# A change to a kernel

A Trainium2 kernel in raw Bass. Each change is traced through the code before it is run; then its result is given, and at the end why.

## The inputs

From the reference program:

~~~python
kernel_name = 'mk_xattn_ffn_d2_seqx_r8_b73f66'
~~~

The reference program's inputs, by name, type and shape:

~~~text
x: float32 [4, 512, 128]
ctx_1024: float32 [4, 154, 128]
mask_Bx1x1xS2_ik0: int32 [4, 1, 1, 154]
L0_xattn_ln1_w: float32 [128]
L0_xattn_ln1_b: float32 [128]
L0_xattn_ln2_w: float32 [128]
L0_xattn_ln2_b: float32 [128]
L0_xattn_Wq: float32 [128, 1024]
L0_xattn_Wkv: float32 [128, 2048]
L0_xattn_Wo: float32 [1024, 128]
L0_ffn_Wr: float32 [128, 8]
L0_ffn_br: float32 [8]
L0_ffn_Wd: float32 [8, 128, 16]
L0_ffn_bd: float32 [8, 16]
L0_ffn_Wu: float32 [8, 16, 128]
L0_ffn_bu: float32 [8, 128]
L1_xattn_Wq: float32 [128, 128]
L1_xattn_bq: float32 [128]
L1_xattn_Wk: float32 [128, 128]
L1_xattn_bk: float32 [128]
L1_xattn_Wv: float32 [128, 128]
L1_xattn_bv: float32 [128]
L1_xattn_Wo: float32 [128, 128]
L1_xattn_bo: float32 [128]
L1_ffn_router_w: float32 [128, 8]
L1_ffn_w1: float32 [8, 128, 352]
L1_ffn_v1: float32 [8, 128, 352]
L1_ffn_w2: float32 [8, 352, 128]
L1_ffn_bias: float32 [128]
~~~

## The kernel

This version passes the check below. Parts that the changes do not touch are left out, as marked.

~~~python
from contextlib import ExitStack
import numpy as np
import concourse.bass as bass
from concourse import mybir
F32 = mybir.dt.float32
F32R = mybir.dt.float32r
BF16 = mybir.dt.bfloat16
I32 = mybir.dt.int32
ALU = mybir.AluOpType
ACT = mybir.ActivationFunctionType
AX = mybir.AxisListType
P = 128
B, S, D = 4, 512, 128
C = 154
CT = C - P
TOK = B * S
NT = TOK // P
QT = S // P
H0, DH0 = 16, 64
PAIRS = H0 // 2
KV0 = C + S
NK = -(-KV0 // P)
KT = NK - 1
KTAIL = KV0 - KT * P
TAIL = KT * P
KC, KO, KH = 334, 332, 333
KW = TAIL + 32
KX = TAIL + 64
E = 8
R = 16
F = 352
H1, DH1 = 16, 8
G1 = 4
F_TILES = [(j * P, min(P, F - j * P)) for j in range(-(-F // P))]
NF = len(F_TILES)
EPS = 1e-5
NEG = -1.0e9
UNITS0 = PAIRS * B
STEPS = UNITS0 * QT
UNITS = 2 * B
LN = QT + 2
N_FIRST = 5
N_PARAMS = 12
GH = 4
UNITS1 = B * GH
TAILS = G1 * CT
def constants():
    p = np.arange(P)
    ident = np.eye(P, dtype=np.float32)
# ... lines 50 to 66 left out
C_IDENT, C_DIM, C_EXP, C_SEL, C_GROUP = 0, P, 2 * P, 2 * P + E, 3 * P + E
C_LOW, C_FIXED, C_PLACE = C_GROUP + G1, C_GROUP + G1 + 2, C_GROUP + G1 + 4
C_ALL = C_PLACE + P
def rounds_of(s):
    u, n = divmod(s, QT)
    if u + 1 >= UNITS0:
        return None
    return [("q", u + 1, 0), ("k", u + 1, 0), ("k", u + 1, 1), ("v", u + 1, 0)][n]
def side_of(s):
    u, n = divmod(s, QT)
    b, i = divmod(u, PAIRS)
    if n == QT - 1:
        return ("vt", u + 1, 0) if u + 1 < UNITS0 else None
    if b > 0 and (i, n) in ((1, 1), (1, 2), (2, 0), (2, 1)):
        return "wo", b - 1, ((1, 1), (1, 2), (2, 0), (2, 1)).index((i, n))
    if b + 1 < B and (i, n) == (3, 0):
        return "xt", b + 1, 0
    return None
def build(nc, a, out):
    with ExitStack() as ctx:
        def sb(name, shape, dt=F32):
            return ctx.enter_context(nc.sbuf_tensor(name, shape, dt))
        def sem(name):
            return ctx.enter_context(nc.semaphore(name))
        ps = ctx.enter_context(nc.psum_tensor("ps", [P, 8, 512], F32))
        flat_ps = ps[:].rearrange("p b k -> p (b k)")
        consts = sb("consts", [P, C_ALL])
        ident = consts[:, C_IDENT:C_IDENT + P]
# ... lines 95 to 106 left out
        sd = sb("sd", [P, B * LN])
        rstd = sb("rstd", [P, B * LN])
        ctxT = sb("ctxT", [P, B, C])
        kvc = sb("kvc", [P, B, C])
        cols = sb("cols", [P, 5])
        rows = sb("rows", [P, 2, D])
        wd = sb("wd", [P, E, R])
# ... lines 114 to 119 left out
        wo0 = sb("wo0", [P, PAIRS, D])
        ws = sb("ws", [P, PAIRS, 2, 3, P], F32R)
        kvf = sb("kvf", [P, KX])
        kvh = sb("kvh", [P, 2, KX], F32R)
        kvl = sb("kvl", [P, 2, KX], F32R)
        qk = sb("qk", [P, 2, 2, S + KV0 + 2], F32R)
        qh, ql = qk[:, 0, :, 0:S], qk[:, 1, :, 0:S]
        kh, kl = qk[:, 0, :, S:S + KV0], qk[:, 1, :, S:S + KV0]
        v0 = sb("v0", [P, 3, NK, P])
        v_own = sb("v_own", [DH0, P])
        prob = sb("prob", [P, 3, 2, KV0])
        prob_tail = sb("prob_tail", [P, 3, DH0])
        nmax = sb("nmax", [P, 3, 2])
        den = sb("den", [P, 3, 2])
        rdn = sb("rdn", [P, 3, 2])
        pT = sb("pT", [P, 2, 2 * KT + 2, S])
        inv = sb("inv", [P, 3, P])
        big = sb("big", [P, 2, PAIRS, S])
        lg = sb("lg", [P, NT, E])
        gate = sb("gate", [P, NT, E])
        g2 = sb("g2", [P, NT, E])
        eq = sb("eq", [P, NT, E])
        hot = sb("hot", [P, NT, E])
        wgt = sb("wgt", [P, NT, E])
        red = sb("red", [P, NT])
        wsum = sb("wsum", [P, NT])
        flat_big = pT[:].rearrange("p s k q -> p (s k q)")
        used = {"n": 0}
        def carve(*shape):
            n = int(np.prod(shape))
            v = flat_big[:, used["n"]:used["n"] + n]
            used["n"] += n
            names = "abcd"[:len(shape)]
            if len(shape) == 1:
                return v
            return v.rearrange(f"p ({' '.join(names)}) -> p {' '.join(names)}", **dict(zip(names, shape)))
        used["n"] = (2 * KT + 2) * S
        ctx_in = carve(B, 2, D)
        ctxn = carve(B, 2, D)
        mask_r = carve(B, C).bitcast(I32)
        valid_r = carve(B, C)
        wraw = big[:, 1, :, 0:3 * P].rearrange("p j (k m) -> p j k m", k=3)
        used["n"] = 0
        probm = carve(2, G1, S)
        probt = carve(2, S)
        vm = carve(GH, D)
        vt = carve(GH, D)
# ... lines 167 to 193 left out
        mask_i = sb("mask_i", [P, B], I32)
        mask_t = sb("mask_t", [P, B], I32)
        wT = flat_big[0:E, 0:TOK]
        flat_big0 = big[:, 0, :, :].rearrange("p j q -> p (j q)")
        xnT = flat_big0[:, 0:TOK]
        acc = flat_big0[:, TOK:2 * TOK].rearrange("p (t d) -> p t d", t=NT)
        hidden = flat_big[:, TOK:2 * TOK]
        used["n"] = 0
        gg = carve(NF, S)
# ... lines 203 to 208 left out
        wcol = sb("wcol", [P, 2, NT])
        names = """x_first x_rest ctx_loaded first_params params_loaded mask_loaded w_loaded
            expert_even expert_odd dve_step pool_step var_ready sd_ready lat_ready
            ct_done ct_act ct_dve xt0_done kvf_ready kv_split ws_split
            pr_done side_done wo_added q_lo k_lo hi_done v_act v_dve
            s_done m_done e_done r_done n_done t0_done t1_done t2_done ev0 ev1 ev2 pv_done o_done
            wo_last x1_done ln_ready xt_done xnT_done logits_done logit_ready gate_exp hT_done h_gelu
# ... lines 216 to 223 left out
        from_one = {"act": ["gelu_done"],
                    "dve": ["x3_done", "o1_done", "h_done", "acc_done"]}
        def link(eng, ins):
            dve_n[0] += 1
            ins.then_inc(s["dve_step"], 1)
            eng.wait_ge(s["dve_step"], dve_n[0])
        pr_no = {("q", 0, 0): 0, ("k", 0, 0): 1, ("k", 0, 1): 2, ("v", 0, 0): 3}
        side_no = {("vt", 0, 0): 0}
        for step in range(STEPS):
            if rounds_of(step) is not None:
                pr_no[rounds_of(step)] = len(pr_no)
            if side_of(step) is not None:
                side_no[side_of(step)] = len(side_no)
        pr_order, side_order = list(pr_no), list(side_no)
        def wait_taken(eng, kind, w, c):
            name, n = {"q": ("q_lo", w + 1), "k": ("k_lo", 2 * w + c + 1), "v": ("v_act", w + 1), "vt": ("v_dve", w + 1),
                       "wo": ("wo_added", QT * w + c + 1), "xt": ("kvf_ready", w + 1)}[kind]
            eng.wait_ge(s[name], n)
        def scores_view(h):
            return flat_ps[:, 1024 * h:1024 * h + 1026].rearrange("p (c k) -> p c k", c=2)[:, :, 0:KH]
        T0, T1, PVB, PR = 4, 5, 6, 7
        CN, CI = [T1, 0, 2, T0], [PVB, 1, 3, PVB]
        block = ctx.enter_context(nc.Block())
        @block.sync
        def _(sp):
            m = a["mask_Bx1x1xS2_ik0"].rearrange("b o u c -> (b o u) c")
            xs = a["x"].rearrange("b (t p) d -> p (b t) d", p=P)
            c = a["ctx_1024"]
            sp.dma_start(x[:, 0:QT, :], xs[:, 0:QT, :]).then_inc(s["x_first"], 16)
            sp.dma_start(ctx_in[:, :, 0, :], c[:, 0:P, :].rearrange("b p d -> p b d")).then_inc(s["ctx_loaded"], 16)
            sp.dma_start(ctx_in[0:CT, :, 1, :], c[:, P:C, :].rearrange("b p d -> p b d")).then_inc(s["ctx_loaded"], 16)
            params = [(consts[:], a["shape_consts"])]
            for n, name in enumerate(["L0_xattn_ln1_w", "L0_xattn_ln1_b", "L0_xattn_ln2_w", "L0_xattn_ln2_b",
                                      "L0_ffn_bd"]):
                src = a[name] if len(a[name].shape) == 1 else a[name].rearrange("e r -> (e r)")
                params.append((cols[:, n:n + 1], src.rearrange("(p o) -> p o", o=1)))
            for n, name in enumerate(["L1_xattn_bo", "L1_ffn_bias"]):
                params.append((rows[:, n, :], a[name].partition_broadcast(P)))
            params.append((wd[:], a["L0_ffn_Wd"].rearrange("e d r -> d e r")))
            params.append((wu[:], a["L0_ffn_Wu"].rearrange("e r d -> (e r) d")))
            params.append((wr0[:], a["L0_ffn_Wr"]))
            params.append((wr1[:], a["L1_ffn_router_w"]))
            params.append((br[:], a["L0_ffn_br"].partition_broadcast(P)))
            params.append((bu[:], a["L0_ffn_bu"]))
            params.append((wo1[:], a["L1_xattn_Wo"]))
            params.append((b_slots[:], a["b_slots"]))
            params.append((wo0[:], a["L0_xattn_Wo"].rearrange("(j p) d -> p j d", p=P)))
            for dst, src in params[:N_FIRST]:
                sp.dma_start(dst, src).then_inc(s["first_params"], 16)
            assert len(params) == N_FIRST + N_PARAMS
            sp.dma_start(x[:, QT:NT, :], xs[:, QT:NT, :]).then_inc(s["x_rest"], 16)
            sp.dma_start(mask_r, m.rearrange("b c -> (b c)").partition_broadcast(P)
                         .rearrange("p (b c) -> p b c", b=B)).then_inc(s["mask_loaded"], 16)
            sp.dma_start(mask_i[:], a["mask_by_key"][0:P, :]).then_inc(s["mask_loaded"], 16)
            sp.wait_ge(s["pool_step"], 1)
            for g in range(G1):
                sp.dma_start(mask_t[CT * g:CT * (g + 1), :], a["mask_by_key"][P:C, :]).then_inc(s["mask_loaded"], 16)
            for dst, src in params[N_FIRST:]:
                sp.dma_start(dst, src).then_inc(s["params_loaded"], 16)
            w1, v1, w2 = a["L1_ffn_w1"], a["L1_ffn_v1"], a["L1_ffn_w2"]
            def load_expert(e, par, name):
                sp.dma_start(we1[:, par, 0, :], w1[bass.ds(e, 1), :, :].rearrange("e d f -> d (e f)")).then_inc(s[name], 16)
                sp.dma_start(we1[:, par, 1, :], v1[bass.ds(e, 1), :, :].rearrange("e d f -> d (e f)")).then_inc(s[name], 16)
                for j, (f0, fn) in enumerate(F_TILES):
                    sp.dma_start(we2[0:fn, par, j, :],
                                 w2[bass.ds(e, 1), f0:f0 + fn, :].rearrange("e f d -> f (e d)")).then_inc(s[name], 16)
            sp.wait_ge(s["wo_last"], QT)
            for dst, src in ((wq1, a["Wq_slots"]), (wk1, a["Wk_slots"]), (wv1h, a["Wv_heads"]),
                             (tails, a["tail_consts"].rearrange("p (h m) -> p h m", h=GH + 1)),
                             (bv1, a["bv_heads"].partition_broadcast(P).rearrange("p (h m) -> p h m", h=GH))):
                sp.dma_start(dst, src).then_inc(s["second_loaded"], 16)
            load_expert(0, 0, "expert_even")
            load_expert(1, 1, "expert_odd")
            with sp.Fori(1, E // 2) as it:
                sp.wait_ge(s["down_done"], it * (2 * B) - B)
                load_expert(it * 2, 0, "expert_even")
                sp.wait_ge(s["down_done"], it * (2 * B))
                load_expert(it * 2 + 1, 1, "expert_odd")
            o = out.rearrange("b (t p) d -> p (b t) d", p=P)
            for c in range(B):
                sp.wait_ge(s["acc_done"], 1 + (E - 1) * B + c + 1)
                sp.dma_start(o[:, QT * c:QT * (c + 1), :], acc[:, QT * c:QT * (c + 1), :]).then_inc(s["out_stored"], 16)
            sp.wait_ge(s["out_stored"], 16 * B)
        @block.tensor
        def _(pe):
            mm = nc.tensor.matmul
            tr = nc.tensor.transpose
            def context_transposes(b):
                if b == B - 1:
                    pe.wait_ge(s["kvf_ready"], 1)
                    pe.wait_ge(s["ct_act"], 1)
                for src, bank in ((ctxn, CN[b]), (ctx_in, CI[b])):
                    tr(ps[:, bank, 0:P], src[:, b, 0, :], ident)
                    last = tr(ps[:, bank, P:C], src[0:CT, b, 1, :], ident[0:CT, 0:CT])
                last.then_inc(s["ct_done"], 1)
            def three_pass(o, w_high, w_low, x_high, x_low):
                mm(o, w_high, x_high, start=True, stop=False)
                mm(o, w_high, x_low, start=False, stop=False)
                return mm(o, w_low, x_high, start=False, stop=True)
            def projection(kind, w, c):
                b, pair = divmod(w, PAIRS)
                n = pr_no[kind, w, c]
                if n > 0:
                    wait_taken(pe, *pr_order[n - 1])
                if pair == 0 and kind == "q":
                    pe.wait_ge(s["kv_split"], 2 * b + 2)
                if b == 0 and kind == "q":
                    pe.wait_ge(s["ws_split"], 3 * pair + 3)
                xh, xl = kvh[:, b % 2, :], kvl[:, b % 2, :]
                if kind == "q":
                    last = three_pass(ps[:, PR, :], ws[:, pair, 0, 0, :], ws[:, pair, 1, 0, :], xh[:, C:KV0], xl[:, C:KV0])
                elif kind == "k":
                    k = slice(0, KC) if c == 0 else slice(KC, KV0)
                    last = three_pass(ps[:, PR, 0:k.stop - k.start], ws[:, pair, 0, 1, :], ws[:, pair, 1, 1, :],
                                      xh[:, k], xl[:, k])
                else:
                    for t in range(QT):
                        k = slice(t * P, (t + 1) * P)
                        last = three_pass(ps[:, PR, k], xh[:, k], xl[:, k], ws[:, pair, 0, 2, :], ws[:, pair, 1, 2, :])
                last.then_inc(s["pr_done"], 1)
            def side(kind, w, c):
                n = side_no[kind, w, c]
                if n > 0:
                    wait_taken(pe, *side_order[n - 1])
                if kind == "vt":
                    b, pair = divmod(w, PAIRS)
                    xh, xl = kvh[:, b % 2, :], kvl[:, b % 2, :]
                    k, kx = slice(QT * P, TAIL), slice(TAIL, KX)
                    wh, wl = ws[:, pair, 0, 2, :], ws[:, pair, 1, 2, :]
                    three_pass(ps[:, T1, 0:P], xh[:, k], xl[:, k], wh, wl)
                    last = three_pass(ps[0:DH0, T1, P:2 * P], xh[:, kx], xl[:, kx], wh, wl)
                elif kind == "wo":
                    if c == 0:
                        pe.wait_ge(s["params_loaded"], 16 * N_PARAMS)
                    pe.wait_ge(s["o_done"], PAIRS * (w + 1))
                    for j in range(PAIRS):
                        last = mm(ps[:, T1, 0:P], big[:, w % 2, j, c * P:(c + 1) * P], wo0[:, j, :],
                                  start=(j == 0), stop=(j == PAIRS - 1))
                else:
                    for t in range(QT):
                        last = tr(ps[:, T1, t * P:(t + 1) * P], xn[:, QT * w + t, :], ident)
                last.then_inc(s["side_done"], 1)
            def scores(t):
                u, n = divmod(t, QT)
                if n == 0:
                    pe.wait_ge(s["q_lo"], u + 1)
                    pe.wait_ge(s["k_lo"], 2 * u + 2)
                if t == 0:
                    pe.wait_ge(s["ct_dve"], B)
                    pe.wait_ge(s["ct_act"], B)
                q = slice(n * P, (n + 1) * P)
                for i, (qs, ks) in enumerate(((qh, kh), (ql, kh), (qh, kl))):
                    for c in range(2):
# ... lines 377 to 384 left out
            def turn_four(t, h):
                pe.wait_ge(s["e_done"], 2 * t + h + 1)
                if h == 0 and t > 0:
                    pe.wait_ge(s["ev2"], t)
                if h == 1 and t > 0:
                    pe.wait_ge(s["ev1"], t)
                for k in range(QT):
                    last = tr(ps[:, T0 + h, k * P:(k + 1) * P], prob[:, t % 3, h, k * P:(k + 1) * P], ident)
                last.then_inc(s["t1_done" if h else "t0_done"], 1)
            def turn_rest(t):
# ... lines 395 to 398 left out
                tr(ps[0:DH0, T0, 2 * P:3 * P], prob_tail[:, t % 3, :], ident)
                tr(ps[:, T0, 3 * P:4 * P], inv[:, t % 3, :], ident).then_inc(s["t2_done"], 1)
            def pv(u, part):
                if part == 0:
                    pe.wait_ge(s["ev0"], QT * u + QT)
                    pe.wait_ge(s["ev1"], QT * u + QT)
                    pe.wait_ge(s["v_act"], u + 1)
                    pe.wait_ge(s["v_dve"], u + 1)
                    if u > 0:
                        pe.wait_ge(s["o_done"], u)
                if part == 2:
                    pe.wait_ge(s["ev2"], QT * u + QT)
                for k in ((0, 1), (2,), (3, 4), (5,))[part]:
                    for h in range(2):
                        i = QT * h + k if k < QT else (2 * QT + h if k == QT else 2 * KT)
                        last = mm(ps[DH0 * h:DH0 * h + DH0, PVB, :], v0[:, u % 3, k, DH0 * h:DH0 * h + DH0],
                                  pT[:, u % 2, i, :], start=(k == 0), stop=(k == KT))
                if part == 3:
                    last.then_inc(s["pv_done"], 1)
            pe.wait_ge(s["first_params"], 16 * N_FIRST)
            pe.wait_ge(s["lat_ready"], 1)
            for t in range(QT):
                last = tr(ps[:, T0, t * P:(t + 1) * P], xn[:, t, :], ident)
            last.then_inc(s["xt0_done"], 1)
            context_transposes(0)
            projection("q", 0, 0)
            projection("k", 0, 0)
            projection("k", 0, 1)
            pe.wait_ge(s["lat_ready"], 2)
            for b in range(1, B):
                context_transposes(b)
            projection("v", 0, 0)
            pe.wait_ge(s["ct_dve"], 1)
            pe.wait_ge(s["ct_act"], 1)
            side("vt", 0, 0)
            for t in range(STEPS + QT + 1):
                if t < STEPS:
                    scores(t)
# ... lines 437 to 443 left out
                    pv((t - 1) // QT - 1, (t - 1) % QT)
                if 1 <= t <= STEPS:
                    turn_four(t - 1, 0)
                    if t == 1:
                        wait_taken(pe, "vt", 0, 0)
                    if side_of(t - 1) is not None:
                        wait_taken(pe, *side_of(t - 1))
                    turn_four(t - 1, 1)
                if t < STEPS and rounds_of(t) is not None:
                    projection(*rounds_of(t))
            pe.wait_ge(s["o_done"], UNITS0)
            for t in range(QT):
                for j in range(PAIRS):
                    last = mm(ps[:, t, 0:P], big[:, (B - 1) % 2, j, t * P:(t + 1) * P], wo0[:, j, :],
                              start=(j == 0), stop=(j == PAIRS - 1))
                last.then_inc(s["wo_last"], 1)
            def transpose_xn(stage, c):
                pe.wait_ge(s["ln_ready"], B * stage + c + 1)
                for t in range(QT):
                    last = nc.tensor.transpose(ps[:, 4 + c, t * P:(t + 1) * P], xn[:, QT * c + t, :], ident)
                last.then_inc(s["xt_done"], 1)
# ... lines 465 to 673 left out
        def _(act):
            cp = nc.scalar.copy
            af = nc.scalar.activation
            for n, name in enumerate(["L0_xattn_Wq", "L0_xattn_Wkv", "L0_xattn_Wkv"]):
                src = a[name][:, H0 * DH0 * (n // 2):H0 * DH0 * (n // 2 + 1)].rearrange("d (j m) -> d j m", j=PAIRS)
                act.dma_start(wraw[:, :, n, :], src).then_inc(s["w_loaded"], 16)
            for n in from_one["act"]:
                act.sem_inc(s[n], 1)
            root_n = [0]
            def roots(first=0, past=NT):
                root_n[0] += 1
                act.wait_ge(s["var_ready"], root_n[0])
                af(sd[:, first:past], mv[:, first:past, 1], ACT.Sqrt).then_inc(s["sd_ready"], 1)
            def context(b):
                act.wait_ge(s["ct_done"], b + 1)
                cp(ctxT[:, b, :], ps[:, CI[b], 0:C]).then_inc(s["ct_act"], 1)
            def high(kind, w, c):
                act.wait_ge(s["pr_done"], pr_no[kind, w, c] + 1)
                if kind == "q":
                    cp(qh[:, w % 2, :], ps[:, PR, :]).then_inc(s["hi_done"], 1)
                elif kind == "k":
                    k = slice(0, KC) if c == 0 else slice(KC, KV0)
                    cp(kh[:, w % 2, k], ps[:, PR, 0:k.stop - k.start]).then_inc(s["hi_done"], 1)
                else:
                    cp(v0[:, w % 3, 0:QT, :], ps[:, PR, :].rearrange("p (t m) -> p t m", t=QT)).then_inc(s["v_act"], 1)
            def exps(t, h):
                act.wait_ge(s["m_done"], 2 * t + h + 1)
                if t > 2 and h == 0:
# ... lines 702 to 704 left out
            def keep_four(t):
# ... lines 706 to 709 left out
                cp(pT[:, u % 2, 0:QT, n * P:(n + 1) * P],
                   ps[:, T0, :].rearrange("p (k q) -> p k q", k=QT)).then_inc(s["ev0"], 1)
            def keep_rest(t):
                u, n = divmod(t, QT)
                act.wait_ge(s["t2_done"], t + 1)
                cp(pT[:, u % 2, 2 * QT:2 * KT + 2, n * P:(n + 1) * P],
                   ps[:, T0, :].rearrange("p (k q) -> p k q", k=4)).then_inc(s["ev2"], 1)
            roots(0, LN)
            context(0)
            roots(LN, B * LN)
            high("q", 0, 0)
            high("k", 0, 0)
            high("k", 0, 1)
            for b in range(1, B):
                context(b)
            high("v", 0, 0)
            for t in range(STEPS + 2):
                if t > 1:
                    keep_rest(t - 2)
# ... lines 729 to 858 left out
        def _(dve):
# ... lines 860 to 869 left out
            def inverse(first, past):
                dve.wait_ge(s["sd_ready"], ln_n[0] + 1)
                ln_n[0] += 1
                link(dve, v.reciprocal(rstd[:, first:past], sd[:, first:past]))
            def apply(t, src, dst):
                p = src.shape[0]
                return ts(dst, src, mv[0:p, t, 0:1], rstd[0:p, t:t + 1], ALU.subtract, ALU.mult)
# ... lines 877 to 887 left out
            def sources(b):
                return ([(LN * b + t, x[:, QT * b + t, :], xn[:, QT * b + t, :]) for t in range(QT)]
                        + [(LN * b + QT, ctx_in[:, b, 0, :], ctxn[:, b, 0, :]),
                           (LN * b + QT + 1, ctx_in[0:CT, b, 1, :], ctxn[0:CT, b, 1, :])])
            def first_stats(*batches):
                moments([(i, src) for b in batches for i, src, _ in sources(b)])
                var = mv[:, LN * batches[0]:LN * (batches[-1] + 1), 1].rearrange("p (b t) -> p b t", t=LN)
                ts(var[:, :, 0:QT], var[:, :, 0:QT], 1.0 + EPS, EPS * EPS, ALU.mult, ALU.add)
                ts(var[:, :, QT:LN], var[:, :, QT:LN], EPS, None, ALU.add).then_inc(s["var_ready"], 1)
            def first_apply(*batches):
                inverse(LN * batches[0], LN * (batches[-1] + 1))
                for b in batches:
                    for i, src, dst in sources(b):
                        ins = apply(i, src, dst)
                ins.then_inc(s["lat_ready"], 1)
            for n in from_one["dve"]:
                dve.sem_inc(s[n], 1)
# ... lines 905 to 909 left out
            def masks():
                dve.wait_ge(s["mask_loaded"], 16 * 6)
                tc(valid_m[:, 0, :], mask_i[:])
                tc(valid_m[:, 1, :], mask_t[:])
                link(dve, tc(valid_r, mask_r))
                ts(valid_m[:], valid_m[:], 0.0, None, ALU.not_equal)
                link(dve, ts(valid_r, valid_r, 0.0, None, ALU.not_equal))
                link(dve, rd(any_valid[:], valid_r, AX.X, ALU.max))
                for k in range(2):
                    ts(mcol[:, :, 2 * k], valid_m[:, k, :], 1.0 / DH1 ** 0.5, None, ALU.mult)
                    ts(mcol[:, :, 2 * k + 1], valid_m[:, k, :], -NEG, NEG, ALU.mult, ALU.add)
                link(dve, ts(valid_r[0:1], valid_r[0:1], -NEG, NEG, ALU.mult, ALU.add))
                for k in range(2):
                    tt(mcol[:, :, 2 * k + 1], mcol[:, :, 2 * k + 1], any_valid[:], ALU.mult)
                link(dve, tc(neg_row[:], valid_r[0:1]))
            def latents_out(b, bank):
                if b > 0:
                    dve.wait_ge(s["kv_split"], 2 * b)
                return ts(kvf[:, 0:S], ps[:, bank, :], cols[:, 2:3], cols[:, 3:4], ALU.mult, ALU.add)
            def context_out(b):
                dve.wait_ge(s["ct_done"], b + 1)
                ts(kvc[:, b, :], ps[:, CN[b], 0:C], cols[:, 0:1], cols[:, 1:2],
                   ALU.mult, ALU.add).then_inc(s["ct_dve"], 1)
            def low(kind, w, c):
                if kind == "v":
                    return
                i = 3 * w + {"q": 1, "k": 2 + c}[kind]
                dve.wait_ge(s["hi_done"], i)
                if kind == "q":
                    tt(ql[:, w % 2, :], ps[:, PR, :], qh[:, w % 2, :].bitcast(F32), ALU.subtract).then_inc(s["q_lo"], 1)
                else:
                    k = slice(0, KC) if c == 0 else slice(KC, KV0)
                    tt(kl[:, w % 2, k], ps[:, PR, 0:k.stop - k.start], kh[:, w % 2, k].bitcast(F32),
                       ALU.subtract).then_inc(s["k_lo"], 1)
            def side_out(kind, w, c):
                dve.wait_ge(s["side_done"], side_no[kind, w, c] + 1)
                if kind == "vt":
                    tc(v0[:, w % 3, QT, :], ps[:, T1, 0:P])
                    tt(v0[0:DH0, w % 3, KT, :], ps[0:DH0, T1, P:2 * P], v_own[:], ALU.mult).then_inc(s["v_dve"], 1)
                elif kind == "wo":
                    tt(x[:, QT * w + c, :], x[:, QT * w + c, :], ps[:, T1, 0:P], ALU.add).then_inc(s["wo_added"], 1)
                else:
                    latents_out(w, T1).then_inc(s["kvf_ready"], 1)
            def take_max(t, h):
                dve.wait_ge(s["s_done"], 2 * t + h + 1)
                rd(nmax[:, t % 3, h:h + 1], scores_view(h), AX.XY, ALU.max, negate=True).then_inc(s["m_done"], 1)
            def invert(t):
                dve.wait_ge(s["e_done"], 2 * t + 2)
                v.reciprocal(rdn[:, t % 3, :], den[:, t % 3, :]).then_inc(s["r_done"], 1)
            def keep_other_four(t):
                u, n = divmod(t, QT)
                dve.wait_ge(s["t1_done"], t + 1)
                if n == 0 and u > 1:
                    dve.wait_ge(s["pv_done"], u - 1)
                tc(pT[:, u % 2, QT:2 * QT, n * P:(n + 1) * P],
                   ps[:, T1, :].rearrange("p (k q) -> p k q", k=QT)).then_inc(s["ev1"], 1)
            def head_out(u):
                b, pair = divmod(u, PAIRS)
                dve.wait_ge(s["pv_done"], u + 1)
                tt(big[:, b % 2, pair, :], ps[:, PVB, :], pT[:, u % 2, 2 * KT + 1, :], ALU.mult).then_inc(s["o_done"], 1)
            dve.wait_ge(s["x_first"], 16)
            dve.wait_ge(s["ctx_loaded"], 32)
            first_stats(0)
            first_apply(0)
            dve.wait_ge(s["first_params"], 16 * N_FIRST)
            dve.wait_ge(s["xt0_done"], 1)
            latents_out(0, T0).then_inc(s["kvf_ready"], 1)
            context_out(0)
            dve.wait_ge(s["x_rest"], 16)
            first_stats(1, 2, 3)
            tc(identb[:], ident)
            tc(neg_place[:], consts[0:1, C_PLACE:C_PLACE + P])
            first_apply(1, 2, 3)
            masks()
            low("q", 0, 0)
            low("k", 0, 0)
            low("k", 0, 1)
            for b in range(1, B):
                context_out(b)
            side_out("vt", 0, 0)
            for t in range(STEPS + QT + 1):
                if t < STEPS:
                    take_max(t, 0)
# ... lines 993 to 998 left out
                    keep_other_four(t - 1)
                if t < STEPS:
                    invert(t)
                if t > QT and (t - 1) % QT == QT - 1:
                    head_out((t - 1) // QT - 1)
            dve.wait_ge(s["params_loaded"], 16 * N_PARAMS)
            tt(b_slots[:], b_slots[:], fixed_rows.unsqueeze(2).broadcast_to([P, 2, GH]),
               ALU.add).then_inc(s["b_slots_done"], 1)
            norm_x(0)
            norm_x(1)
# ... lines 1009 to 1184 left out
        def _(pool):
# ... lines 1186 to 1192 left out
            def split_weights(pair):
                raw = wraw[:, pair, :, :]
                g.tensor_scalar(raw[:, 0, :], raw[:, 0, :], 1.0 / DH0 ** 0.5, None, ALU.mult).then_inc(s["ws_split"], 1)
                pool.wait_ge(s["ws_split"], 3 * pair + 1)
                g.tensor_copy(ws[:, pair, 0, :, :], raw).then_inc(s["ws_split"], 1)
                pool.wait_ge(s["ws_split"], 3 * pair + 2)
                g.tensor_tensor(ws[:, pair, 1, :, :], raw, ws[:, pair, 0, :, :].bitcast(F32),
                                ALU.subtract).then_inc(s["ws_split"], 1)
            def split_kv(b):
                pool.wait_ge(s["kvf_ready"], b + 1)
                pool.wait_ge(s["ct_dve"], b + 1)
                parts = ((slice(0, C), kvc[:, b, :]), (slice(C, KV0), kvf[:, 0:S]),
                         (slice(KW, KW + KTAIL), kvf[:, S - KTAIL:S]))
                for cols_of, src in parts:
                    ins = g.tensor_copy(kvh[:, b % 2, cols_of], src)
                ins.then_inc(s["kv_split"], 1)
                pool.wait_ge(s["kv_split"], 2 * b + 1)
                for cols_of, src in parts:
                    ins = g.tensor_tensor(kvl[:, b % 2, cols_of], src, kvh[:, b % 2, cols_of].bitcast(F32), ALU.subtract)
                ins.then_inc(s["kv_split"], 1)
            def tails_and_sums(t):
                if t > 2:
                    pool.wait_ge(s["t2_done"], t - 2)
                for h in range(2):
                    pool.wait_ge(s["e_done"], 2 * t + h + 1)
                    g.tensor_copy(prob_tail[:, t % 3, 32 * h:32 * h + KTAIL],
                                  prob[:, t % 3, h, TAIL:KV0]).then_inc(s["n_done"], 1)
                pool.wait_ge(s["r_done"], t + 1)
                g.tensor_copy(inv[:, t % 3, :].rearrange("p (h d) -> p h d", h=2),
                              rdn[:, t % 3, :].unsqueeze(2).broadcast_to([P, 2, DH0])).then_inc(s["n_done"], 1)
            pool.wait_ge(s["w_loaded"], 48)
            split_weights(0)
            split_kv(0)
            split_weights(1)
            for t in range(STEPS):
                u, n = divmod(t, QT)
                tails_and_sums(t)
                if n == 1 and u + 2 < PAIRS:
                    split_weights(u + 2)
                if n == 2 and u % PAIRS == 3 and u + PAIRS < UNITS0:
                    split_kv(u // PAIRS + 1)
            def context1(b):
                if not (isinstance(b, int) and b == 0):
                    pool.wait_ge(s["kv1_proj"], GH * b)
                src = ctxT[:, bass.ds(b, 1), :].rearrange("p b c -> p (b c)")
                g.tensor_copy(cT[:, 0:P], src[:, 0:P])
# ... lines 1239 to 1281 left out
_INS = ["x", "ctx_1024", "mask_Bx1x1xS2_ik0", "L0_xattn_ln1_w", "L0_xattn_ln1_b", "L0_xattn_ln2_w", "L0_xattn_ln2_b",
# ... lines 1283 to 1293 left out
def kernel(**inputs):
# ... lines 1295 to 1306 left out
    args = {n[3:-5]: nc.dram_tensor(n, v.shape, mybir.dt.from_np(v.dtype), kind="ExternalInput").ap()
            for n, v in arrays.items()}
    out = nc.dram_tensor("out_0_dram", (B, S, D), F32, kind="ExternalOutput").ap()
# ... lines 1310 to 1313 left out
~~~

## The check

Each version is built for the chip and then run in the instruction-level simulator with its race detector on. The run must end, and the outputs must be finite and agree with the reference within bounds. A version can fail by a data race, a semaphore race, a deadlock, NaN or inf, wrong values, a read of memory that it has not written, or a refusal by the build. The simulator fills memory that was never written with NaN and refuses most reads of bytes that still belong to an earlier tile.

## Change 1, to the kernel above

~~~diff
--- before.py
+++ after.py
@@ -36,6 +36,10 @@
 EPS = 1e-5
 NEG = -1.0e9
 UNITS0 = PAIRS * B
+VP = 4
+VN = VP * P
+GROUPS = UNITS0 // VP
+RING = 12
 STEPS = UNITS0 * QT
 UNITS = 2 * B
 LN = QT + 2
@@ -67,16 +71,28 @@
 C_IDENT, C_DIM, C_EXP, C_SEL, C_GROUP = 0, P, 2 * P, 2 * P + E, 3 * P + E
 C_LOW, C_FIXED, C_PLACE = C_GROUP + G1, C_GROUP + G1 + 2, C_GROUP + G1 + 4
 C_ALL = C_PLACE + P
+def values_of(s):
+    u, n = divmod(s, QT)
+    g, i = divmod(u, VP)
+    if g == 0 and s < QT:
+        return (("v", 0, QT - 1) if n == QT - 1 else None), ("v", 0, s if s < QT - 1 else QT)
+    if s == QT:
+        return None, ("v", 0, KT)
+    if n == QT - 1 and i > 0 and g + 1 < GROUPS:
+        return ("v", g + 1, i - 1), ("v", g + 1, i + 2)
+    return None, None
 def rounds_of(s):
     u, n = divmod(s, QT)
+    if n == QT - 1:
+        return values_of(s)[0]
     if u + 1 >= UNITS0:
         return None
-    return [("q", u + 1, 0), ("k", u + 1, 0), ("k", u + 1, 1), ("v", u + 1, 0)][n]
+    return [("q", u + 1, 0), ("k", u + 1, 0), ("k", u + 1, 1)][n]
 def side_of(s):
     u, n = divmod(s, QT)
     b, i = divmod(u, PAIRS)
-    if n == QT - 1:
-        return ("vt", u + 1, 0) if u + 1 < UNITS0 else None
+    if values_of(s)[1] is not None:
+        return values_of(s)[1]
     if b > 0 and (i, n) in ((1, 1), (1, 2), (2, 0), (2, 1)):
         return "wo", b - 1, ((1, 1), (1, 2), (2, 0), (2, 1)).index((i, n))
     if b + 1 < B and (i, n) == (3, 0):
@@ -125,7 +141,7 @@
         qk = sb("qk", [P, 2, 2, S + KV0 + 2], F32R)
         qh, ql = qk[:, 0, :, 0:S], qk[:, 1, :, 0:S]
         kh, kl = qk[:, 0, :, S:S + KV0], qk[:, 1, :, S:S + KV0]
-        v0 = sb("v0", [P, 3, NK, P])
+        v0 = sb("v0", [P, 2, NK, VN])
         v_own = sb("v_own", [DH0, P])
         prob = sb("prob", [P, 3, 2, KV0])
         prob_tail = sb("prob_tail", [P, 3, DH0])
@@ -134,13 +150,10 @@
         rdn = sb("rdn", [P, 3, 2])
         pT = sb("pT", [P, 2, 2 * KT + 2, S])
         inv = sb("inv", [P, 3, P])
-        big = sb("big", [P, 2, PAIRS, S])
-        lg = sb("lg", [P, NT, E])
-        gate = sb("gate", [P, NT, E])
-        g2 = sb("g2", [P, NT, E])
-        eq = sb("eq", [P, NT, E])
-        hot = sb("hot", [P, NT, E])
-        wgt = sb("wgt", [P, NT, E])
+        big = sb("big", [P, RING, S])
+        flat_prob = prob[:].rearrange("p s h k -> p (s h k)")
+        lg, gate, g2, eq, hot, wgt = (flat_prob[:, S + i * NT * E:S + (i + 1) * NT * E].rearrange("p (t e) -> p t e", e=E)
+                                      for i in range(6))
         red = sb("red", [P, NT])
         wsum = sb("wsum", [P, NT])
         flat_big = pT[:].rearrange("p s k q -> p (s k q)")
@@ -158,7 +171,8 @@
         ctxn = carve(B, 2, D)
         mask_r = carve(B, C).bitcast(I32)
         valid_r = carve(B, C)
-        wraw = big[:, 1, :, 0:3 * P].rearrange("p j (k m) -> p j k m", k=3)
+        wraw = big[:].rearrange("p j q -> p (j q)")[:, (RING * S - PAIRS * 3 * P):].rearrange(
+            "p (j k m) -> p j k m", j=PAIRS, k=3)
         used["n"] = 0
         probm = carve(2, G1, S)
         probt = carve(2, S)
@@ -194,9 +208,9 @@
         mask_i = sb("mask_i", [P, B], I32)
         mask_t = sb("mask_t", [P, B], I32)
         wT = flat_big[0:E, 0:TOK]
-        flat_big0 = big[:, 0, :, :].rearrange("p j q -> p (j q)")
-        xnT = flat_big0[:, 0:TOK]
-        acc = flat_big0[:, TOK:2 * TOK].rearrange("p (t d) -> p t d", t=NT)
+        flat_big0 = big[:].rearrange("p j q -> p (j q)")
+        xnT = flat_big0[:, 2 * TOK:3 * TOK]
+        acc = flat_big0[:, 0:TOK].rearrange("p (t d) -> p t d", t=NT)
         hidden = flat_big[:, TOK:2 * TOK]
         used["n"] = 0
         gg = carve(NF, S)
@@ -209,7 +223,7 @@
         wcol = sb("wcol", [P, 2, NT])
         names = """x_first x_rest ctx_loaded first_params params_loaded mask_loaded w_loaded
             expert_even expert_odd dve_step pool_step var_ready sd_ready lat_ready
-            ct_done ct_act ct_dve xt0_done kvf_ready kv_split ws_split
+            ct_done ct_taken xt0_done kvf_ready kv_split ws_split
             pr_done side_done wo_added q_lo k_lo hi_done v_act v_dve
             s_done m_done e_done r_done n_done t0_done t1_done t2_done ev0 ev1 ev2 pv_done o_done
             wo_last x1_done ln_ready xt_done xnT_done logits_done logit_ready gate_exp hT_done h_gelu
@@ -227,22 +241,23 @@
             dve_n[0] += 1
             ins.then_inc(s["dve_step"], 1)
             eng.wait_ge(s["dve_step"], dve_n[0])
-        pr_no = {("q", 0, 0): 0, ("k", 0, 0): 1, ("k", 0, 1): 2, ("v", 0, 0): 3}
-        side_no = {("vt", 0, 0): 0}
+        pr_no = {("q", 0, 0): 0, ("k", 0, 0): 1, ("k", 0, 1): 2}
+        side_no, v_no, v_taken = {}, {}, {"v_act": 0, "v_dve": 0}
         for step in range(STEPS):
-            if rounds_of(step) is not None:
-                pr_no[rounds_of(step)] = len(pr_no)
-            if side_of(step) is not None:
-                side_no[side_of(step)] = len(side_no)
+            for r, numbers, name in ((rounds_of(step), pr_no, "v_act"), (side_of(step), side_no, "v_dve")):
+                if r is not None:
+                    numbers[r] = len(numbers)
+                    if r[0] == "v":
+                        v_taken[name] += 1
+                        v_no[r] = (name, v_taken[name])
         pr_order, side_order = list(pr_no), list(side_no)
         def wait_taken(eng, kind, w, c):
-            name, n = {"q": ("q_lo", w + 1), "k": ("k_lo", 2 * w + c + 1), "v": ("v_act", w + 1), "vt": ("v_dve", w + 1),
+            name, n = {"q": ("q_lo", w + 1), "k": ("k_lo", 2 * w + c + 1), "v": v_no.get((kind, w, c)),
                        "wo": ("wo_added", QT * w + c + 1), "xt": ("kvf_ready", w + 1)}[kind]
             eng.wait_ge(s[name], n)
         def scores_view(h):
             return flat_ps[:, 1024 * h:1024 * h + 1026].rearrange("p (c k) -> p c k", c=2)[:, :, 0:KH]
         T0, T1, PVB, PR = 4, 5, 6, 7
-        CN, CI = [T1, 0, 2, T0], [PVB, 1, 3, PVB]
         block = ctx.enter_context(nc.Block())
         @block.sync
         def _(sp):
@@ -308,20 +323,27 @@
         def _(pe):
             mm = nc.tensor.matmul
             tr = nc.tensor.transpose
-            def context_transposes(b):
-                if b == B - 1:
-                    pe.wait_ge(s["kvf_ready"], 1)
-                    pe.wait_ge(s["ct_act"], 1)
-                for src, bank in ((ctxn, CN[b]), (ctx_in, CI[b])):
-                    tr(ps[:, bank, 0:P], src[:, b, 0, :], ident)
-                    last = tr(ps[:, bank, P:C], src[0:CT, b, 1, :], ident[0:CT, 0:CT])
+            def context_transposes(b, bank):
+                for k, src in enumerate((ctxn, ctx_in)):
+                    tr(ps[:, bank, 160 * k:160 * k + P], src[:, b, 0, :], ident)
+                    last = tr(ps[:, bank, 160 * k + P:160 * k + C], src[0:CT, b, 1, :], ident[0:CT, 0:CT])
                 last.then_inc(s["ct_done"], 1)
+            def values(g, kt, bank):
+                b, pair = divmod(g * VP, PAIRS)
+                pairs = slice(pair, pair + VP)
+                if g > 1 and kt == 0:
+                    pe.wait_ge(s["pv_done"], VP * (g - 1))
+                if b == 0:
+                    pe.wait_ge(s["ws_split"], 3 * (pair + VP))
+                k = slice(kt * P, (kt + 1) * P) if kt < KT else slice(TAIL, KX)
+                return three_pass(ps[0:k.stop - k.start, bank, :].rearrange("p (j m) -> p j m", j=VP),
+                                  kvh[:, b % 2, k], kvl[:, b % 2, k], ws[:, pairs, 0, 2, :], ws[:, pairs, 1, 2, :])
             def three_pass(o, w_high, w_low, x_high, x_low):
                 mm(o, w_high, x_high, start=True, stop=False)
                 mm(o, w_high, x_low, start=False, stop=False)
                 return mm(o, w_low, x_high, start=False, stop=True)
             def projection(kind, w, c):
-                b, pair = divmod(w, PAIRS)
+                b, pair = divmod(w, PAIRS) if kind != "v" else (0, 0)
                 n = pr_no[kind, w, c]
                 if n > 0:
                     wait_taken(pe, *pr_order[n - 1])
@@ -337,29 +359,23 @@
                     last = three_pass(ps[:, PR, 0:k.stop - k.start], ws[:, pair, 0, 1, :], ws[:, pair, 1, 1, :],
                                       xh[:, k], xl[:, k])
                 else:
-                    for t in range(QT):
-                        k = slice(t * P, (t + 1) * P)
-                        last = three_pass(ps[:, PR, k], xh[:, k], xl[:, k], ws[:, pair, 0, 2, :], ws[:, pair, 1, 2, :])
+                    last = values(w, c, PR)
                 last.then_inc(s["pr_done"], 1)
             def side(kind, w, c):
                 n = side_no[kind, w, c]
                 if n > 0:
                     wait_taken(pe, *side_order[n - 1])
-                if kind == "vt":
-                    b, pair = divmod(w, PAIRS)
-                    xh, xl = kvh[:, b % 2, :], kvl[:, b % 2, :]
-                    k, kx = slice(QT * P, TAIL), slice(TAIL, KX)
-                    wh, wl = ws[:, pair, 0, 2, :], ws[:, pair, 1, 2, :]
-                    three_pass(ps[:, T1, 0:P], xh[:, k], xl[:, k], wh, wl)
-                    last = three_pass(ps[0:DH0, T1, P:2 * P], xh[:, kx], xl[:, kx], wh, wl)
+                if kind == "v":
+                    last = values(w, c, T1)
                 elif kind == "wo":
                     if c == 0:
                         pe.wait_ge(s["params_loaded"], 16 * N_PARAMS)
                     pe.wait_ge(s["o_done"], PAIRS * (w + 1))
                     for j in range(PAIRS):
-                        last = mm(ps[:, T1, 0:P], big[:, w % 2, j, c * P:(c + 1) * P], wo0[:, j, :],
+                        last = mm(ps[:, T1, 0:P], big[:, (PAIRS * w + j) % RING, c * P:(c + 1) * P], wo0[:, j, :],
                                   start=(j == 0), stop=(j == PAIRS - 1))
                 else:
+                    pe.wait_ge(s["lat_ready"], w + 2)
                     for t in range(QT):
                         last = tr(ps[:, T1, t * P:(t + 1) * P], xn[:, QT * w + t, :], ident)
                 last.then_inc(s["side_done"], 1)
@@ -368,9 +384,6 @@
                 if n == 0:
                     pe.wait_ge(s["q_lo"], u + 1)
                     pe.wait_ge(s["k_lo"], 2 * u + 2)
-                if t == 0:
-                    pe.wait_ge(s["ct_dve"], B)
-                    pe.wait_ge(s["ct_act"], B)
                 q = slice(n * P, (n + 1) * P)
                 for i, (qs, ks) in enumerate(((qh, kh), (ql, kh), (qh, kl))):
                     for c in range(2):
@@ -402,16 +415,16 @@
                 if part == 0:
                     pe.wait_ge(s["ev0"], QT * u + QT)
                     pe.wait_ge(s["ev1"], QT * u + QT)
-                    pe.wait_ge(s["v_act"], u + 1)
-                    pe.wait_ge(s["v_dve"], u + 1)
                     if u > 0:
                         pe.wait_ge(s["o_done"], u)
                 if part == 2:
                     pe.wait_ge(s["ev2"], QT * u + QT)
                 for k in ((0, 1), (2,), (3, 4), (5,))[part]:
+                    if u % VP == 0:
+                        wait_taken(pe, "v", u // VP, k)
                     for h in range(2):
                         i = QT * h + k if k < QT else (2 * QT + h if k == QT else 2 * KT)
-                        last = mm(ps[DH0 * h:DH0 * h + DH0, PVB, :], v0[:, u % 3, k, DH0 * h:DH0 * h + DH0],
+                        last = mm(ps[DH0 * h:DH0 * h + DH0, PVB, :], v0[:, u // VP % 2, k, P * (u % VP) + DH0 * h:P * (u % VP) + DH0 * h + DH0],
                                   pT[:, u % 2, i, :], start=(k == 0), stop=(k == KT))
                 if part == 3:
                     last.then_inc(s["pv_done"], 1)
@@ -420,17 +433,15 @@
             for t in range(QT):
                 last = tr(ps[:, T0, t * P:(t + 1) * P], xn[:, t, :], ident)
             last.then_inc(s["xt0_done"], 1)
-            context_transposes(0)
+            context_transposes(0, T1)
             projection("q", 0, 0)
             projection("k", 0, 0)
             projection("k", 0, 1)
             pe.wait_ge(s["lat_ready"], 2)
             for b in range(1, B):
-                context_transposes(b)
-            projection("v", 0, 0)
-            pe.wait_ge(s["ct_dve"], 1)
-            pe.wait_ge(s["ct_act"], 1)
-            side("vt", 0, 0)
+                context_transposes(b, b - 1)
+            pe.wait_ge(s["kvf_ready"], 1)
+            pe.wait_ge(s["ct_taken"], B)
             for t in range(STEPS + QT + 1):
                 if t < STEPS:
                     scores(t)
@@ -444,8 +455,6 @@
                     pv((t - 1) // QT - 1, (t - 1) % QT)
                 if 1 <= t <= STEPS:
                     turn_four(t - 1, 0)
-                    if t == 1:
-                        wait_taken(pe, "vt", 0, 0)
                     if side_of(t - 1) is not None:
                         wait_taken(pe, *side_of(t - 1))
                     turn_four(t - 1, 1)
@@ -454,7 +463,7 @@
             pe.wait_ge(s["o_done"], UNITS0)
             for t in range(QT):
                 for j in range(PAIRS):
-                    last = mm(ps[:, t, 0:P], big[:, (B - 1) % 2, j, t * P:(t + 1) * P], wo0[:, j, :],
+                    last = mm(ps[:, t, 0:P], big[:, (UNITS0 - PAIRS + j) % RING, t * P:(t + 1) * P], wo0[:, j, :],
                               start=(j == 0), stop=(j == PAIRS - 1))
                 last.then_inc(s["wo_last"], 1)
             def transpose_xn(stage, c):
@@ -684,9 +693,6 @@
                 root_n[0] += 1
                 act.wait_ge(s["var_ready"], root_n[0])
                 af(sd[:, first:past], mv[:, first:past, 1], ACT.Sqrt).then_inc(s["sd_ready"], 1)
-            def context(b):
-                act.wait_ge(s["ct_done"], b + 1)
-                cp(ctxT[:, b, :], ps[:, CI[b], 0:C]).then_inc(s["ct_act"], 1)
             def high(kind, w, c):
                 act.wait_ge(s["pr_done"], pr_no[kind, w, c] + 1)
                 if kind == "q":
@@ -695,7 +701,7 @@
                     k = slice(0, KC) if c == 0 else slice(KC, KV0)
                     cp(kh[:, w % 2, k], ps[:, PR, 0:k.stop - k.start]).then_inc(s["hi_done"], 1)
                 else:
-                    cp(v0[:, w % 3, 0:QT, :], ps[:, PR, :].rearrange("p (t m) -> p t m", t=QT)).then_inc(s["v_act"], 1)
+                    cp(v0[:, w % 2, c, :], ps[:, PR, :]).then_inc(s["v_act"], 1)
             def exps(t, h):
                 act.wait_ge(s["m_done"], 2 * t + h + 1)
                 if t > 2 and h == 0:
@@ -715,14 +721,10 @@
                 cp(pT[:, u % 2, 2 * QT:2 * KT + 2, n * P:(n + 1) * P],
                    ps[:, T0, :].rearrange("p (k q) -> p k q", k=4)).then_inc(s["ev2"], 1)
             roots(0, LN)
-            context(0)
             roots(LN, B * LN)
             high("q", 0, 0)
             high("k", 0, 0)
             high("k", 0, 1)
-            for b in range(1, B):
-                context(b)
-            high("v", 0, 0)
             for t in range(STEPS + 2):
                 if t > 1:
                     keep_rest(t - 2)
@@ -894,11 +896,9 @@
                 var = mv[:, LN * batches[0]:LN * (batches[-1] + 1), 1].rearrange("p (b t) -> p b t", t=LN)
                 ts(var[:, :, 0:QT], var[:, :, 0:QT], 1.0 + EPS, EPS * EPS, ALU.mult, ALU.add)
                 ts(var[:, :, QT:LN], var[:, :, QT:LN], EPS, None, ALU.add).then_inc(s["var_ready"], 1)
-            def first_apply(*batches):
-                inverse(LN * batches[0], LN * (batches[-1] + 1))
-                for b in batches:
-                    for i, src, dst in sources(b):
-                        ins = apply(i, src, dst)
+            def first_apply(tiles):
+                for i, src, dst in tiles:
+                    ins = apply(i, src, dst)
                 ins.then_inc(s["lat_ready"], 1)
             for n in from_one["dve"]:
                 dve.sem_inc(s[n], 1)
@@ -926,10 +926,9 @@
                 if b > 0:
                     dve.wait_ge(s["kv_split"], 2 * b)
                 return ts(kvf[:, 0:S], ps[:, bank, :], cols[:, 2:3], cols[:, 3:4], ALU.mult, ALU.add)
-            def context_out(b):
-                dve.wait_ge(s["ct_done"], b + 1)
-                ts(kvc[:, b, :], ps[:, CN[b], 0:C], cols[:, 0:1], cols[:, 1:2],
-                   ALU.mult, ALU.add).then_inc(s["ct_dve"], 1)
+            def context_out(b, bank):
+                ts(kvc[:, b, :], ps[:, bank, 0:C], cols[:, 0:1], cols[:, 1:2], ALU.mult, ALU.add)
+                tc(ctxT[:, b, :], ps[:, bank, 160:160 + C]).then_inc(s["ct_taken"], 1)
             def low(kind, w, c):
                 if kind == "v":
                     return
@@ -943,9 +942,12 @@
                        ALU.subtract).then_inc(s["k_lo"], 1)
             def side_out(kind, w, c):
                 dve.wait_ge(s["side_done"], side_no[kind, w, c] + 1)
-                if kind == "vt":
-                    tc(v0[:, w % 3, QT, :], ps[:, T1, 0:P])
-                    tt(v0[0:DH0, w % 3, KT, :], ps[0:DH0, T1, P:2 * P], v_own[:], ALU.mult).then_inc(s["v_dve"], 1)
+                if kind == "v" and c < KT:
+                    tc(v0[:, w % 2, c, :], ps[:, T1, :]).then_inc(s["v_dve"], 1)
+                elif kind == "v":
+                    tt(v0[0:DH0, w % 2, KT, :].rearrange("p (j m) -> p j m", j=VP),
+                       ps[0:DH0, T1, :].rearrange("p (j m) -> p j m", j=VP),
+                       v_own[:].unsqueeze(1).broadcast_to([DH0, VP, P]), ALU.mult).then_inc(s["v_dve"], 1)
                 elif kind == "wo":
                     tt(x[:, QT * w + c, :], x[:, QT * w + c, :], ps[:, T1, 0:P], ALU.add).then_inc(s["wo_added"], 1)
                 else:
@@ -964,29 +966,30 @@
                 tc(pT[:, u % 2, QT:2 * QT, n * P:(n + 1) * P],
                    ps[:, T1, :].rearrange("p (k q) -> p k q", k=QT)).then_inc(s["ev1"], 1)
             def head_out(u):
-                b, pair = divmod(u, PAIRS)
                 dve.wait_ge(s["pv_done"], u + 1)
-                tt(big[:, b % 2, pair, :], ps[:, PVB, :], pT[:, u % 2, 2 * KT + 1, :], ALU.mult).then_inc(s["o_done"], 1)
+                tt(big[:, u % RING, :], ps[:, PVB, :], pT[:, u % 2, 2 * KT + 1, :], ALU.mult).then_inc(s["o_done"], 1)
             dve.wait_ge(s["x_first"], 16)
             dve.wait_ge(s["ctx_loaded"], 32)
             first_stats(0)
-            first_apply(0)
+            inverse(0, LN)
+            first_apply(sources(0))
             dve.wait_ge(s["first_params"], 16 * N_FIRST)
             dve.wait_ge(s["xt0_done"], 1)
             latents_out(0, T0).then_inc(s["kvf_ready"], 1)
-            context_out(0)
+            dve.wait_ge(s["ct_done"], 1)
+            context_out(0, T1)
             dve.wait_ge(s["x_rest"], 16)
             first_stats(1, 2, 3)
             tc(identb[:], ident)
             tc(neg_place[:], consts[0:1, C_PLACE:C_PLACE + P])
-            first_apply(1, 2, 3)
-            masks()
+            inverse(LN, B * LN)
+            first_apply([tile for b in range(1, B) for tile in sources(b)[QT:LN]])
             low("q", 0, 0)
             low("k", 0, 0)
             low("k", 0, 1)
             for b in range(1, B):
-                context_out(b)
-            side_out("vt", 0, 0)
+                dve.wait_ge(s["ct_done"], b + 1)
+                context_out(b, b - 1)
             for t in range(STEPS + QT + 1):
                 if t < STEPS:
                     take_max(t, 0)
@@ -999,6 +1002,10 @@
                     keep_other_four(t - 1)
                 if t < STEPS:
                     invert(t)
+                if t % (QT * PAIRS) == 2 * QT and t + QT * PAIRS < STEPS:
+                    first_apply(sources(t // (QT * PAIRS) + 1)[0:QT])
+                if t == 2:
+                    masks()
                 if t > QT and (t - 1) % QT == QT - 1:
                     head_out((t - 1) // QT - 1)
             dve.wait_ge(s["params_loaded"], 16 * N_PARAMS)
@@ -1200,7 +1207,7 @@
                                 ALU.subtract).then_inc(s["ws_split"], 1)
             def split_kv(b):
                 pool.wait_ge(s["kvf_ready"], b + 1)
-                pool.wait_ge(s["ct_dve"], b + 1)
+                pool.wait_ge(s["ct_taken"], b + 1)
                 parts = ((slice(0, C), kvc[:, b, :]), (slice(C, KV0), kvf[:, 0:S]),
                          (slice(KW, KW + KTAIL), kvf[:, S - KTAIL:S]))
                 for cols_of, src in parts:
@@ -1223,12 +1230,13 @@
             pool.wait_ge(s["w_loaded"], 48)
             split_weights(0)
             split_kv(0)
-            split_weights(1)
+            for pair in range(1, VP):
+                split_weights(pair)
             for t in range(STEPS):
                 u, n = divmod(t, QT)
                 tails_and_sums(t)
-                if n == 1 and u + 2 < PAIRS:
-                    split_weights(u + 2)
+                if t < PAIRS - VP:
+                    split_weights(VP + t)
                 if n == 2 and u % PAIRS == 3 and u + PAIRS < UNITS0:
                     split_kv(u // PAIRS + 1)
             def context1(b):
~~~

### Trace

1. The diff in order.
 - Constants VP=4, VN=512, GROUPS=8, RING=12.
 - `values_of`, `rounds_of`, `side_of`: value projections go per group of 4 pairs and key tile.
 - `v0` is [P,2,6,512]; `big` is a 12-slot ring; `lg..wgt` become views of `prob`; `wraw`, `xnT`, `acc` move inside `big`.
 - `ct_act`/`ct_dve` become `ct_taken`; new `v_no` numbering; `CN`/`CI` go.
 - PE: context transposes share one bank (cols 0:154, 160:314); `values`; the `pv` waits; `wo` indices; `xt` waits `lat_ready`.
 - ACT: `context` removed; `high` copies one v tile.
 - DVE: `first_apply` split, `context_out` copies both, `side_out` v, `masks` at t=2, late `first_apply` at t%32==8.
 - Pool: `ct_taken`; `split_weights` order.

2. Schedule by hand. s=0,1,2: side v(0,0),(0,1),(0,2). s=3: round v(0,3), side v(0,4). s=4: side v(0,5). In group g, units 4g+1..4g+3 at n=3 give rounds v(g+1,0..2) and sides v(g+1,3..5), so all 6 tiles exist. The last are at s=16*6+15=111 for g+1=7. `wo` and `xt` use n=0,1,2 and do not meet n=3; s=4 is in batch 0, i=1, where neither exists.

3. Counts. v_act: (0,3)=1, (1,0)=2. v_dve: (0,0)=1, (0,1)=2, (0,2)=3, (0,4)=4, (0,5)=5. `pv(0)` parts fall at t=5..8; k=0,1 at t=5 need v_dve 1 and 2, k=3 at t=7 needs v_act 1, k=5 at t=8 needs v_dve 5, whose side belongs to s=4. Group 1's last values are at s=15, and `pv(4)` begins at t=21. No cycle appears. `hi_done` still counts three per unit, as `low` assumes.

4. Does reuse of `v0` slot g%2 clash with PV reads? For g=2, v(2,0) is at s=23; `pv(3)` part 3 is at t=20. The explicit wait is pv_done>=4. The side tiles carry no such wait, but their matmuls stand behind `pv(3)` in PE's queue, and the Trainium skill's TensorE page states that MATMULs start and complete in program order. `side_done` and `pr_done` therefore cover the old reads.

5. Is `kvh[:,1]` ready for group 2? The wait `kv_split` 2*b+2 sits only under `kind == "q"` with pair 0: q(8) at s=28. Values for group 2 are read at s=23, earlier than that wait. Before the change v(8) came after q(8). This is the sharpest suspicion.
 Pool runs `split_kv(1)` at t=14, before `tails_and_sums(15)`, whose `inv` and `prob_tail` copies increment `n_done`. PE's `turn_rest` transposes those very tiles; its opening lines are left out, though printed ACT `keep_rest(t - 2)` waits its `t2_done`. Another printed chain exists: at t=20 PE finished `pv(3)`, which waited ev2>=16, thus t2_done>=16 and the transpose of `inv` for t=15. That value comes from a Pool instruction issued after both halves of `split_kv(1)`. Each Pool core takes its share of instructions in order and completion joins all eight, so the later completion implies the earlier ones. The order holds, given that `turn_rest` waits for the `inv` it reads. The same spacing holds for b=2 (split t=46, use s=55) and b=3 (78, 87).

6. Overwrite of `kvh`: `split_kv(2)` at t=46 replaces batch 0, whose last value read is s=15 and whose last k round is s=26. Closed through e_done for step 46.

7. Weights. Pool splits pair 0, then kv 0, then 1..3, none waiting on the step loop; group 0 waits ws_split>=12. Pairs 4..7 follow t=0..3; group 1 at s=7 waits 24. `wraw` is columns 3072:6144, slots 6..11. `head_out(6)` writes slot 6 at t=32, after PE's wait for 24 and `pv_done`. Slots 0..5 never held weights.

8. Ring. Batch 0 in slots 0..7 is read by `wo` for s=37..41; `head_out(12)` refills slot 0 at t=56, after DVE has consumed those sides. At t=88, `head_out(20)` writes slot 8, last holding unit 8 (batch 1), read through s=73. The last batch is 24..31, slots 0..7, matching `(UNITS0 - PAIRS + j) % RING`. `xnT` covers slots 8..11 (units 20..23, read by s=105). `acc` covers slots 0..3, which `wo_last` reads; its writes belong to the second FFN, behind `wo_last` and the x update.

9. Start-up. Context 0 goes to bank T1, contexts 1..3 to banks 0..2; PE waits kvf_ready 1 and ct_taken 4 before scores touch 0..3 or a side touches T1. The two fp32 sources occupy disjoint columns; a transpose's flag clears bits, not data, and nothing accumulates. `context_out` increments after its second op on the FIFO engine, covering `kvc`. DVE orders `low` before contexts 1..3, as PE does; lat_ready 2 is given before `low`. No deadlock.

10. `lat_ready`: 1, 2, then 3, 4, 5 at t=8, 40, 72. `xt` w=1 at s=12 waits 3; w=2 at 44 waits 4; w=3 at 76 waits 5. `x` of batch w is still unmodified, since `wo` for w follows its batch.

11. `masks` at t=2. `mask_r`/`valid_r` lie at columns 2048..3279 of pT slot 1, tiles 4..6. Their first overwrite is `keep_other_four(4)` on DVE at t=5, after `link` waits. ACT's first write to slot 1 tiles 0..3 is behind t0_done 5, after all context transposes. Where `valid_m` lives is left out; no guess is made.

12. Operands. `values`: stationary 128 or 64 columns, moving [128,4,128], output 512 fp32, one bank. The tail covers 64 partitions, and `v_own` broadcasts to [64,4,128]. VectorE takes one PSUM input there. Partitions 64..127 of v0's KT tile are read by `pv`; their fill is in lines left out. It needs to be generic over the second and last dims, and the unchanged printed diff gives no contrary evidence.

13. The `prob` views use columns 512:1280 of 3996. They are first needed in the router, after `head_out(31)`, hence after every PE and Pool read of `prob`. Later uses of `prob` are left out. Space: v0 +15360, big -8192, gates -3072, net +4096 bytes per partition; the total cannot be formed.

14. Weighing: no certain fault stands. The riskiest new access is the group 2 read of `kvh` at s=23 ahead of q(8)'s `kv_split` wait, closed by `pe.wait_ge(s["ev2"], QT * u + QT)` through `inv` and Pool order. Remaining doubt lies in the space total and hidden aliases. The forecast is a pass.

Verdict before the run: it passes the check (chance of passing: 80 in 100).

### Result

The version passed the check. It also gave the right result on a Trainium2 chip.

## Why change 1 passed

A near version failed with a data race:

~~~text
RaceCondition: Single-core race (core 0)
WRITE(pT) without proper synchronization with prior op WRITE(pT) that updates mask_loaded to 16, but this WRITE only waited on mask_loaded >= 0. The prior op is SDMA packets on HWDGE queue of SP (qSPDynamicHW) engines 0,1,2,3,4,5,6,7,8,9,10,11,12,13,14,15 (#9 on engine 0).
Prior Instruction I-61 :  SP DMACopy out=[dt.int32@pT_set+8192:[[12288, 128], [1, 616]]] in=[dt.int32@in_mask_Bx1x1xS2_ik0_dram_set:[[0, 128], [1, 616]]] queue=qSPDynamicHW mode=Copy oob_is_err=True cce_op=AluOpType.bypass single_packet=False ant_dge_precooked=True  update:S[mask_loaded]+=16
[cut]
~~~

From that version to this one (the hunks that bear on the fault; 11 others are left out):

~~~diff
--- before.py
+++ after.py
@@ -96,6 +96,6 @@
     if b > 0 and (i, n) in ((1, 1), (1, 2), (2, 0), (2, 1)):
         return "wo", b - 1, ((1, 1), (1, 2), (2, 0), (2, 1)).index((i, n))
-    if b + 1 < B and (i, n) in ((2, 2), (3, 0)):
-        return ("ct" if n else "xt"), b + 1, 0
+    if b + 1 < B and (i, n) == (3, 0):
+        return "xt", b + 1, 0
     return None
 def build(nc, a, out):
@@ -439,10 +434,13 @@
                 last = tr(ps[:, T0, t * P:(t + 1) * P], xn[:, t, :], ident)
             last.then_inc(s["xt0_done"], 1)
-            context_transposes(0, T1).then_inc(s["ct_done"], 1)
+            context_transposes(0, T1)
             projection("q", 0, 0)
             projection("k", 0, 0)
             projection("k", 0, 1)
+            pe.wait_ge(s["lat_ready"], 2)
+            for b in range(1, B):
+                context_transposes(b, b - 1)
             pe.wait_ge(s["kvf_ready"], 1)
-            pe.wait_ge(s["ct_taken"], 1)
+            pe.wait_ge(s["ct_taken"], B)
             for t in range(STEPS + QT + 1):
                 if t < STEPS:
@@ -1006,6 +1004,6 @@
                     invert(t)
                 if t % (QT * PAIRS) == 2 * QT and t + QT * PAIRS < STEPS:
-                    first_apply(t // (QT * PAIRS) + 1)
-                if t == 2 * QT + 1:
+                    first_apply(sources(t // (QT * PAIRS) + 1)[0:QT])
+                if t == 2:
                     masks()
                 if t > QT and (t - 1) % QT == QT - 1:
~~~

The tightest place is the scratch inside `pT`. `used["n"] = (2 * KT + 2) * S` is 6144, so `ctx_in` and `ctxn` fill columns 6144 to 8191, `mask_r` 8192 to 8807 and `valid_r` 8808 to 9423. These are tiles 0 to 6 of slot 1. `keep_other_four(4)`, called at t=5, writes tiles 4 to 7 of that slot.

This version calls `masks()` at `if t == 2:`. Its `dve.wait_ge(s["mask_loaded"], 16 * 6)` and its reads therefore precede that write on the same in-order engine.

The near version called it at `t == 2 * QT + 1`, which is 9. Its message gives a prior DMA of 616 int32 at `pT_set+8192` and a later pT write that "only waited on mask_loaded >= 0". The later instruction is cut; it is likely `keep_other_four(4)`. The deciding rule is the message's: a write over DMA'd bytes must be ordered after that DMA, here by a wait on its semaphore.

The context half is closed too. Contexts 1 to 3 are now transposed before the loop, and PE waits `ct_taken` B. In the near version context 1 was a side task of step 10, likely after tiles 0 to 3 were rewritten; no run shows that fault.

The earlier value projections read `kvh` behind the `ev2` chain, which likely orders them; part of it lies in left-out lines.

The trace in hindsight. Step 11 decided it: it placed `mask_r` and `valid_r` in tiles 4 to 6 of slot 1 and the first overwrite at t=5, after `masks` at t=2. The near run confirms that hazard. Step 14 ranked the `kvh` read of step 23 as riskiest instead; that order holds in the run, though step 5 assumed what `turn_rest` waits for. Step 11 also leaned on the left-out `keep_four`, step 8 on unseen writers of `acc`, step 12 on an unseen fill of `v0`, and step 13 on unseen later uses of `prob`. The pass settles the space total and shows no fault from these aliases.

To carry over. When work on data staged inside a reused buffer moves into the main loop, compute its columns and find the first iteration that overwrites them; the DMA wait and the last read must come before it.
